# A change to a kernel

A Trainium2 kernel in Tile for eight cores. Each change is traced through the code before it is run; then its result is given, and at the end why.

## The inputs

From the reference program:

~~~python
kernel_name = 'mk_prb_d1_jaxref_r8_a4a056'
~~~

The reference program's inputs, by name, type and shape, before any split over the cores:

~~~text
L0_attn_residual: bfloat16 [32, 256, 128]
L0_attn_W_Q: bfloat16 [16, 128, 64]
L0_attn_W_K: bfloat16 [16, 128, 64]
L0_attn_W_V: bfloat16 [16, 128, 64]
L0_attn_W_O: bfloat16 [1024, 128]
L0_attn_b_Q: bfloat16 [16, 64]
L0_attn_b_K: bfloat16 [16, 64]
L0_attn_b_V: bfloat16 [16, 64]
L0_attn_b_O: bfloat16 [128]
L0_ffn_Wq: bfloat16 [128, 128]
L0_ffn_routers: bfloat16 [255, 128]
L0_ffn_leaf_keys: bfloat16 [256, 128]
L0_ffn_leaf_values: bfloat16 [256, 128]
L0_ffn_Wout_w: bfloat16 [128, 128]
L0_ffn_Wout_b: bfloat16 [128]
~~~

## The kernel

This version passes the check below.

~~~python
import numpy as np
import concourse.tile as tile
from concourse import bass, mybir
from concourse.libnrt import get_dma_mask_from_physical, logical_to_physical_core_id
F32 = mybir.dt.float32
BF = mybir.dt.bfloat16
ALU = mybir.AluOpType
ACTF = mybir.ActivationFunctionType
ET = mybir.EngineType
NB = 4
NT = 8
NG = 8
def input_shard_spec():
    return {"L0_attn_residual": (("core_a", "core_b", "hbm"), None, None)}
def kernel(tc, ins, outs):
    nc = tc.nc
    out = outs[0]
    x_d = ins["L0_attn_residual"]
    from contextlib import ExitStack
    st = ExitStack()
    with st:
        const = st.enter_context(tc.tile_pool(name="const", bufs=1))
        work = st.enter_context(tc.tile_pool(name="work", bufs=2))
        ps_s = st.enter_context(tc.tile_pool(name="ps_s", bufs=2, space=bass.MemoryType.PSUM))
        ps_m = st.enter_context(tc.tile_pool(name="ps_m", bufs=4, space=bass.MemoryType.PSUM))
        def misc(dt=F32):
            return ps_m.tile([128, 512 if dt == F32 else 1024], dt, name="m", tag="m")
        x_sb = const.tile([128, NT, 128], BF, name="x_sb")
        xv = x_d.rearrange("b (s p) m -> p (b s) m", p=128)
        wq = const.tile([128, 16, 64], BF, name="wq")
        wk = const.tile([128, 16, 64], BF, name="wk")
        wv = const.tile([128, 16, 64], BF, name="wv")
        wo = const.tile([128, NG, 128], BF, name="wo")
        bias_in = const.tile([24, 128], BF, name="bias_in")
        rout = const.tile([128, 2, 128], BF, name="rout")
        fwq = const.tile([128, 128], BF, name="fwq")
        lv_in = const.tile([128, 2, 128], BF, name="lv_in")
        wout_in = const.tile([128, 128], BF, name="wout_in")
        brow = const.tile([1, 2, 128], BF, name="brow")
        wqd = ins["L0_attn_W_Q"].rearrange("h m d -> m h d")
        wkd = ins["L0_attn_W_K"].rearrange("h m d -> m h d")
        wvd = ins["L0_attn_W_V"].rearrange("h m d -> m h d")
        r_d = ins["L0_ffn_routers"]
        def bload(eng, i, n):
            eng.dma_start(out=bias_in[8 * i:8 * i + 8, :], in_=ins[n].rearrange("(g t) d -> g (t d)", t=2))
        nc.vector.memset(rout[:, 1, :], 0.0)
        nc.sync.dma_start(out=x_sb[:, 0:2, :], in_=xv[:, 0:2, :])
        bload(nc.scalar, 0, "L0_attn_b_Q")
        bload(nc.scalar, 1, "L0_attn_b_K")
        bload(nc.scalar, 2, "L0_attn_b_V")
        nc.sync.dma_start(out=wq[:, 0:8, :], in_=wqd[:, 0:8, :])
        nc.scalar.dma_start(out=wk[:, 0:8, :], in_=wkd[:, 0:8, :])
        nc.sync.dma_start(out=wv[:, 0:8, :], in_=wvd[:, 0:8, :])
        nc.sync.dma_start(out=wv[:, 8:16, :], in_=wvd[:, 8:16, :])
        nc.sync.dma_start(out=x_sb[:, 2:4, :], in_=xv[:, 2:4, :])
        nc.sync.dma_start(out=wq[:, 8:16, :], in_=wqd[:, 8:16, :])
        nc.sync.dma_start(out=wk[:, 8:16, :], in_=wkd[:, 8:16, :])
        nc.sync.dma_start(out=rout[:, 0, :], in_=r_d[0:128, :])
        nc.sync.dma_start(out=rout[0:127, 1, :], in_=r_d[128:255, :])
        nc.sync.dma_start(out=fwq[:], in_=ins["L0_ffn_Wq"][:, :])
        nc.sync.dma_start(out=lv_in[:], in_=ins["L0_ffn_leaf_values"].rearrange("(i two) d -> i two d", two=2))
        nc.sync.dma_start(out=wout_in[:], in_=ins["L0_ffn_Wout_w"][:, :])
        nc.sync.dma_start(out=wo[:], in_=ins["L0_attn_W_O"].rearrange("(g p) m -> p g m", p=128))
        nc.sync.dma_start(out=brow[:, 0, :], in_=ins["L0_attn_b_O"][:].unsqueeze(0))
        nc.sync.dma_start(out=brow[:, 1, :], in_=ins["L0_ffn_Wout_b"][:].unsqueeze(0))
        nc.sync.dma_start(out=x_sb[:, 4:8, :], in_=xv[:, 4:8, :])
        ident = const.tile([128, 128], BF, name="ident")
        nc.gpsimd.memset(ident[:], 0.0)
        nc.gpsimd.affine_select(out=ident[:], in_=ident[:], pattern=[[-1, 128]],
                                compare_op=ALU.not_equal, fill=1.0, base=0, channel_multiplier=1)
        ones = const.tile([128, 512], BF, name="ones")
        nc.vector.memset(ones[:], 1.0)
        v_sb = const.tile([128, NT, 16, 65], BF, name="v_sb")
        nc.vector.memset(v_sb[:, :, :, 64:65], 1.0)
        mhalf = const.tile([128, 2], F32, name="mhalf")
        nc.vector.memset(mhalf[:], -0.5)
        def warm(n):
            for _ in range(n):
                pm = misc()
                nc.tensor.matmul(pm[:], ones[:, 0:128], ones[:], start=True, stop=True)
        xn = const.tile([128, NT, 128], BF, name="xn")
        xnT = const.tile([128, NT, 128], BF, name="xnT")
        stats = const.tile([128, NT, 6], F32, name="stats")
        mv = const.tile([128, NT, 2], F32, name="mv")
        rstd = const.tile([128, NT], F32, name="rstd")
        def ln_stats(b, eng):
            sl = slice(2 * b, 2 * b + 2)
            for t in range(2 * b, 2 * b + 2):
                nc.vector.bn_stats(out=stats[:, t, :], in_=x_sb[:, t, :])
            for t in range(2 * b, 2 * b + 2):
                nc.vector.bn_aggr(out=mv[:, t, :], in_=stats[:, t, :])
            nc.vector.tensor_scalar(out=rstd[:, sl], in0=mv[:, sl, 1], scalar1=1e-5, scalar2=None, op0=ALU.add)
            nc.gpsimd.tensor_tensor(out=rstd[:, sl], in0=rstd[:, sl], in1=mhalf[:], op=ALU.pow)
            for t in range(2 * b, 2 * b + 2):
                eng.tensor_scalar(out=xn[:, t, :], in0=x_sb[:, t, :], scalar1=mv[:, t, 0:1],
                                  scalar2=rstd[:, t:t + 1], op0=ALU.subtract, op1=ALU.mult)
        def ln_T(b):
            sl = slice(2 * b, 2 * b + 2)
            pt = misc(BF)
            for i, t in enumerate(range(2 * b, 2 * b + 2)):
                nc.tensor.transpose(pt[:, i * 128:(i + 1) * 128], xn[:, t, :], ident[:])
            nc.vector.tensor_copy(out=xnT[:, sl, :], in_=pt[:, 0:256].rearrange("p (t m) -> p t m", t=2))
        biasT = const.tile([128, 24], F32, name="biasT")
        bvT = const.tile([128, NG], BF, name="bvT")
        def prep_bias():
            pt = misc(BF)
            nc.tensor.transpose(pt[:, 0:24], bias_in[:], ident[0:24, 0:24])
            nc.vector.tensor_copy(out=biasT[:], in_=pt[:, 0:24])
            nc.vector.tensor_copy(out=bvT[:], in_=pt[:, 16:24])
        rT = const.tile([128, 256], BF, name="rT")
        RT = const.tile([128, 256], BF, name="RT")
        lvT = const.tile([128, 2, 128], BF, name="lvT")
        woutT = const.tile([128, 2, 128], BF, name="woutT")
        LV = const.tile([128, 2, 128], BF, name="LV")
        xc = const.tile([128, NT, 128], F32, name="xc")
        bsum = const.tile([128, 128], F32, name="bsum")
        def prep_ffn():
            pt = misc(BF)
            for i in range(2):
                nc.tensor.transpose(pt[:, i * 128:(i + 1) * 128], rout[:, i, :], ident[:])
            nc.vector.tensor_copy(out=rT[:], in_=pt[:, 0:256])
            pm = misc()
            nc.tensor.matmul(pm[:, 0:256], fwq[:], rT[:], start=True, stop=True)
            nc.vector.tensor_copy(out=RT[:], in_=pm[:, 0:256])
        def prep_lv():
            pt = misc(BF)
            for i in range(2):
                nc.tensor.transpose(pt[:, i * 128:i * 128 + 128], lv_in[:, i, :], ident[:])
            nc.tensor.transpose(pt[:, 256:384], wout_in[:], ident[:])
            nc.scalar.copy(out=lvT[:], in_=pt[:, 0:256].rearrange("p (t m) -> p t m", t=2))
            nc.scalar.copy(out=woutT[:, 0, :], in_=pt[:, 256:384])
            nc.scalar.mul(out=woutT[:, 1, :], in_=pt[:, 256:384], mul=-1.0)
            pm = misc()
            nc.tensor.matmul(pm[:, 0:128], lvT[:, 0, :], woutT[:, 0, :], start=True, stop=True)
            nc.tensor.matmul(pm[:, 128:256], lvT[:, 1, :], woutT[:, 0, :], start=True, stop=False)
            nc.tensor.matmul(pm[:, 128:256], lvT[:, 0, :], woutT[:, 1, :], start=False, stop=True)
            nc.vector.tensor_copy(out=LV[:], in_=pm[:, 0:256].rearrange("p (t m) -> p t m", t=2))
        def prep_const():
            pm = misc()
            for g in range(NG):
                nc.tensor.matmul(pm[:, 0:128], bvT[:, g:g + 1].broadcast_to([128, 128]), wo[:, g, :],
                                 start=(g == 0), stop=False)
            nc.tensor.matmul(pm[:, 0:128], ones[0:1, 0:128], brow[:, 0, :], start=False, stop=False)
            nc.tensor.matmul(pm[:, 0:128], ones[0:1, 0:128], brow[:, 1, :], start=False, stop=True)
            nc.vector.tensor_copy(out=bsum[:], in_=pm[:, 0:128])
        def prep_xc(b):
            sl = slice(2 * b, 2 * b + 2)
            nc.gpsimd.tensor_tensor(out=xc[:, sl, :], in0=bsum[:].unsqueeze(1).broadcast_to([128, 2, 128]),
                                    in1=x_sb[:, sl, :], op=ALU.add)
        qkT = {}
        def stage_qk(b, g):
            pm = misc()
            rhs = xnT[:, 2 * b:2 * b + 2, :]
            nc.tensor.matmul(pm[:, 0:256], wq[:, 2 * g:2 * g + 2, :], rhs, start=True, stop=True)
            nc.tensor.matmul(pm[:, 256:512], wk[:, 2 * g:2 * g + 2, :], rhs, start=True, stop=True)
            t = work.tile([128, 2, 256], BF, name="qkT", tag="qkT", bufs=6)
            bias = biasT[:, 0:16].rearrange("p (w g) -> p w g", w=2)[:, :, g:g + 1].broadcast_to([128, 2, 256])
            nc.vector.tensor_tensor(out=t[:], in0=pm[:].rearrange("p (w n) -> p w n", w=2), in1=bias, op=ALU.add)
            qkT[b, g] = t
        def stage_v(b, c):
            hf, t = c // 2, 2 * b + c % 2
            pm = misc()
            nc.tensor.matmul(pm[:], xnT[:, t, :], wv[:, 8 * hf:8 * hf + 8, :], start=True, stop=True)
            nc.scalar.copy(out=v_sb[:, t, 8 * hf:8 * hf + 8, 0:64], in_=pm[:].rearrange("p (h d) -> p h d", h=8))
        pP = {}
        def stage_s(b, g):
            t = qkT.pop((b, g))
            s = ps_s.tile([128, 2, 512], F32, name="s", tag="s")
            for kt in range(2):
                for hd in range(2):
                    r = slice(64 * hd, 64 * hd + 64)
                    o = s[:, hd, 0:256] if kt == 0 else s[:, hd, 256:384]
                    nc.tensor.matmul(o, t[r, 1, kt * 128:kt * 128 + 128], t[r, 0, kt * 128:256], start=True, stop=True)
            p = work.tile([128, 2, 3, 128], BF, name="p", tag="p", bufs=5)
            nc.scalar.activation(out=p[:].rearrange("p h c q -> p h (c q)"), in_=s[:, :, 0:384], func=ACTF.Exp, scale=0.125)
            nc.gpsimd.affine_select(out=p[:, :, 0:3:2, :], in_=p[:, :, 0:3:2, :], pattern=[[0, 2], [0, 2], [1, 128]],
                                    compare_op=ALU.is_ge, fill=0.0, base=0, channel_multiplier=-1)
            pP[b, g] = p
        oN = {}
        def stage_o(b, g):
            o = misc()
            ov = o[:, 0:260].rearrange("p (t h c) -> p t h c", t=2, c=65)
            p = pP.pop((b, g))
            for hd in range(2):
                h = 2 * g + hd
                nc.tensor.matmul(ov[:, 0, hd, :], p[:, hd, 0, :], v_sb[:, 2 * b, h, :], start=True, stop=True)
                nc.tensor.matmul(ov[:, 1, hd, :], p[:, hd, 1, :], v_sb[:, 2 * b, h, :], start=True, stop=False)
                nc.tensor.matmul(ov[:, 1, hd, :], p[:, hd, 2, :], v_sb[:, 2 * b + 1, h, :], start=False, stop=True)
            r = work.tile([128, 2, 2], F32, name="r", tag="r", bufs=3)
            nc.vector.reciprocal(out=r[:], in_=ov[:, :, :, 64])
            on = work.tile([128, 2, 2, 64], BF, name="on", tag="on", bufs=5)
            nc.vector.tensor_tensor(out=on[:], in0=ov[:, :, :, 0:64],
                                    in1=r[:].unsqueeze(3).broadcast_to([128, 2, 2, 64]), op=ALU.mult)
            oN[b, g] = on
        oT = {}
        def stage_t(b, g4, eng):
            if b not in oT:
                oT[b] = work.tile([128, NG, 2, 128], BF, name="oT", tag="oT", bufs=2)
            pt = misc(BF)
            for pr in range(2):
                on = oN.pop((b, 2 * g4 + pr))
                for t in range(2):
                    c = (2 * pr + t) * 128
                    nc.tensor.transpose(pt[:, c:c + 128], on[:, t, :, :], ident[:])
            dst = oT[b][:, 2 * g4:2 * g4 + 2, :, :]
            src = pt[:, 0:512].rearrange("p (g t q) -> p g t q", g=2, t=2)
            if eng is nc.scalar:
                nc.scalar.copy(out=dst, in_=src)
            else:
                nc.vector.tensor_copy(out=dst, in_=src)
        gates = {}
        feat = {}
        def ffn_gate(hf, i):
            if hf not in gates:
                gates[hf] = work.tile([128, 4, 256], F32, name="gate", tag="gate", bufs=1)
            g = gates[hf]
            pm = misc()
            for j in range(2):
                nc.tensor.matmul(pm[:, j * 256:j * 256 + 256], xnT[:, 4 * hf + 2 * i + j, :], RT[:], start=True, stop=True)
            nc.scalar.activation(out=g[:, 2 * i:2 * i + 2, :], in_=pm[:].rearrange("p (t n) -> p t n", t=2),
                                 func=ACTF.Tanh, scale=0.5)
        def ffn_tree(hf):
            g = gates[hf]
            steps = []
            steps.append(lambda: nc.vector.tensor_scalar(out=g[:], in0=g[:], scalar1=0.5, scalar2=0.5, op0=ALU.mult, op1=ALU.add))
            lps = [work.tile([128, 4, 1 << l, 2], F32, name=f"lp{l}", tag=f"lp{l}", bufs=1) for l in range(6)]
            f = work.tile([128, 4, 2, 128], BF, name="feat", tag="feat", bufs=2)
            feat[hf] = f
            l0 = lps[0]
            steps.append(lambda: nc.gpsimd.tensor_copy(out=l0[:, :, :, 1], in_=g[:, :, 0:1]))
            steps.append(lambda: nc.gpsimd.tensor_scalar(out=l0[:, :, :, 0], in0=g[:, :, 0:1], scalar1=-1.0, scalar2=1.0,
                                                         op0=ALU.mult, op1=ALU.add))
            for l in range(1, 7):
                n = 1 << l
                cur = lps[l - 1][:].rearrange("p t n w -> p t (n w)")
                gl = g[:, :, n - 1:2 * n - 1]
                nx = lps[l][:] if l < 6 else f[:, :, 0, :].rearrange("p t (n w) -> p t n w", w=2)
                def mk(cur=cur, gl=gl, nx=nx):
                    nc.gpsimd.tensor_tensor(out=nx[:, :, :, 1], in0=cur, in1=gl, op=ALU.mult)
                def mk2(cur=cur, nx=nx):
                    nc.gpsimd.tensor_tensor(out=nx[:, :, :, 0], in0=cur, in1=nx[:, :, :, 1], op=ALU.subtract)
                steps += [mk, mk2]
            steps.append(lambda: nc.gpsimd.tensor_tensor(out=f[:, :, 1, :], in0=f[:, :, 0, :], in1=g[:, :, 127:255], op=ALU.mult))
            return steps
        fT = {}
        def ffn_t(b):
            f = feat[b // 2]
            pt = misc(BF)
            for t in range(2):
                for w in range(2):
                    c = (2 * t + w) * 128
                    nc.tensor.transpose(pt[:, c:c + 128], f[:, 2 * (b % 2) + t, w, :], ident[:])
            ft = work.tile([128, 2, 2, 128], BF, name="fT", tag="fT", bufs=2)
            nc.vector.tensor_copy(out=ft[:], in_=pt[:, 0:512].rearrange("p (t w q) -> p t w q", t=2, w=2))
            fT[b] = ft
        out_sb = const.tile([128, NT, 128], BF, name="out_sb")
        acc = {}
        def e_start(b, ng):
            acc[b] = [misc(), misc()] if b == NB - 1 else [misc()] * 2
            for t in range(2):
                o = acc[b][t][:, t * 128:t * 128 + 128]
                nc.tensor.matmul(o, fT[b][:, t, 0, :], LV[:, 0, :], start=True, stop=False)
                nc.tensor.matmul(o, fT[b][:, t, 1, :], LV[:, 1, :], start=False, stop=False)
                for g in range(ng):
                    nc.tensor.matmul(o, oT[b][:, g, t, :], wo[:, g, :], start=False, stop=(g == NG - 1))
        def e_finish(b, ng):
            for t in range(2):
                o = acc[b][t][:, t * 128:t * 128 + 128]
                for g in range(ng, NG):
                    nc.tensor.matmul(o, oT[b][:, g, t, :], wo[:, g, :], start=False, stop=(g == NG - 1))
            if b == NB - 1:
                for t in range(2):
                    nc.vector.tensor_tensor(out=out_sb[:, 2 * b + t, :], in0=acc[b][t][:, t * 128:t * 128 + 128],
                                            in1=xc[:, 2 * b + t, :], op=ALU.add)
            else:
                sl = slice(2 * b, 2 * b + 2)
                nc.vector.tensor_tensor(out=out_sb[:, sl, :], in0=acc[b][0][:, 0:256].rearrange("p (t m) -> p t m", t=2),
                                        in1=xc[:, sl, :], op=ALU.add)
        recv = const.tile([128, 7, NT, 128], BF, name="recv")
        cc = st.enter_context(tc.collective(replica_groups=[list(range(8))], shared_outs=[recv[:]], sems=4))
        ov = out.rearrange("(r b) (s p) m -> r b p s m", r=8, p=128)
        def nmask(src_l, dst_l):
            return bin(get_dma_mask_from_physical(logical_to_physical_core_id(src_l), logical_to_physical_core_id(dst_l))).count("1")
        def send(b):
            sl = slice(2 * b, 2 * b + 2)
            nc.sync.dma_start(out=ov[0, b], in_=out_sb[:, sl, :])
            for arm in tc.SwitchCoreId([ET.Pool, ET.SP], n=128):
                rank = arm.logical % 8
                root = logical_to_physical_core_id(arm.logical - rank)
                if rank == 0:
                    if b == 0:
                        cc.wait_entry_barrier(synchronizes=[recv[:]])
                    cc.wait_inc(cc.sems[b], sum(nmask(arm.logical + r, arm.logical) for r in range(1, 8)),
                                acquire=[recv[:, :, sl, :]])
                    for r in range(1, 8):
                        nc.sync.dma_start(out=ov[r, b], in_=recv[:, r - 1, sl, :])
                else:
                    mask = get_dma_mask_from_physical(logical_to_physical_core_id(arm.logical), root)
                    cc.remote_dma(recv[:, rank - 1, sl, :], out_sb[:, sl, :], remote_sem=cc.sems[b],
                                  pid=root % 8, routing_id=arm.pa.rid, dma_engine_mask=mask)
        NU = 4 * NB
        with tc.manual_schedule(engines={ET.PE, ET.Activation, ET.DVE, ET.Pool}):
            warm(8)
            prep_bias()
            ln_stats(0, nc.vector)
            ln_T(0)
            trees = {}
            for i in range(-2, NU + 1):
                if 0 <= i + 1 < NU:
                    b, g4 = divmod(i + 1, 4)
                    stage_s(b, 2 * g4)
                    stage_s(b, 2 * g4 + 1)
                if 0 <= i + 2 < NU:
                    b, g4 = divmod(i + 2, 4)
                    stage_qk(b, 2 * g4)
                    stage_qk(b, 2 * g4 + 1)
                if i == -1:
                    for c in range(4):
                        stage_v(0, c)
                if 0 <= i < NU - 4:
                    stage_v(i // 4 + 1, i % 4)
                if 0 <= i < NU:
                    b, g4 = divmod(i, 4)
                    stage_o(b, 2 * g4)
                    stage_o(b, 2 * g4 + 1)
                if i == NU:
                    pass
                if 0 <= i - 1 < NU:
                    b, g4 = divmod(i - 1, 4)
                    stage_t(b, g4, nc.scalar if g4 % 2 == 0 and i < NU else nc.vector)
                if i == -1:
                    ln_stats(1, nc.vector)
                    ln_T(1)
                if i == 1:
                    prep_ffn()
                    ffn_gate(0, 0)
                    ffn_gate(0, 1)
                    trees[0] = ffn_tree(0)
                    prep_const()
                    prep_xc(0)
                if i == 2:
                    ln_stats(2, nc.gpsimd)
                if i == 3:
                    ln_T(2)
                    prep_lv()
                    ln_stats(3, nc.gpsimd)
                if i == 4:
                    ln_T(3)
                if i == 6:
                    ffn_gate(1, 0)
                    ffn_gate(1, 1)
                    trees[1] = ffn_tree(1)
                if i in (3, 5, 7):
                    prep_xc((i - 1) // 2)
                if i in (1, 2, 3, 4):
                    for f in trees[0][4 * (i - 1):4 * i]:
                        f()
                if i in (6, 7, 8, 9):
                    for f in trees[1][4 * (i - 6):4 * (i - 5)]:
                        f()
                if i in (5, 9, 13):
                    b = (i - 5) // 4
                    ffn_t(b)
                    e_start(b, NG)
                    e_finish(b, NG)
                if i in (6, 10, 14):
                    send((i - 6) // 4)
                if i == NU - 1:
                    ffn_t(3)
                    e_start(3, 6)
                if i == NU:
                    e_finish(3, 6)
                    send(3)
~~~

## The check

Each version is built for the chip and then run in the instruction-level simulator with its race detector on. The run must end, and the outputs must be finite and agree with the reference within bounds. A version can fail by a data race, a semaphore race, a deadlock, NaN or inf, wrong values, a read of memory that it has not written, or a refusal by the build. The simulator fills memory that was never written with NaN and refuses most reads of bytes that still belong to an earlier tile. Tile gives a tile its slot at its first write; tiles of one tag take their slots in the order in which the code first writes them, while other ready work may be reordered; a deadlock over slots is found when the kernel is built.

## Change 1, to the kernel above

~~~diff
--- before.py
+++ after.py
@@ -83,7 +83,7 @@
         stats = const.tile([128, NT, 6], F32, name="stats")
         mv = const.tile([128, NT, 2], F32, name="mv")
         rstd = const.tile([128, NT], F32, name="rstd")
-        def ln_stats(b, eng):
+        def ln_stats(b):
             sl = slice(2 * b, 2 * b + 2)
             for t in range(2 * b, 2 * b + 2):
                 nc.vector.bn_stats(out=stats[:, t, :], in_=x_sb[:, t, :])
@@ -91,9 +91,10 @@
                 nc.vector.bn_aggr(out=mv[:, t, :], in_=stats[:, t, :])
             nc.vector.tensor_scalar(out=rstd[:, sl], in0=mv[:, sl, 1], scalar1=1e-5, scalar2=None, op0=ALU.add)
             nc.gpsimd.tensor_tensor(out=rstd[:, sl], in0=rstd[:, sl], in1=mhalf[:], op=ALU.pow)
+        def ln_norm(b):
             for t in range(2 * b, 2 * b + 2):
-                eng.tensor_scalar(out=xn[:, t, :], in0=x_sb[:, t, :], scalar1=mv[:, t, 0:1],
-                                  scalar2=rstd[:, t:t + 1], op0=ALU.subtract, op1=ALU.mult)
+                nc.vector.tensor_scalar(out=xn[:, t, :], in0=x_sb[:, t, :], scalar1=mv[:, t, 0:1],
+                                        scalar2=rstd[:, t:t + 1], op0=ALU.subtract, op1=ALU.mult)
         def ln_T(b):
             sl = slice(2 * b, 2 * b + 2)
             pt = misc(BF)
@@ -109,32 +110,31 @@
             nc.vector.tensor_copy(out=bvT[:], in_=pt[:, 16:24])
         rT = const.tile([128, 256], BF, name="rT")
         RT = const.tile([128, 256], BF, name="RT")
-        lvT = const.tile([128, 2, 128], BF, name="lvT")
-        woutT = const.tile([128, 2, 128], BF, name="woutT")
+        lwT = const.tile([128, 3, 128], BF, name="lwT")
         LV = const.tile([128, 2, 128], BF, name="LV")
         xc = const.tile([128, NT, 128], F32, name="xc")
         bsum = const.tile([128, 128], F32, name="bsum")
-        def prep_ffn():
+        def prep_r1():
             pt = misc(BF)
             for i in range(2):
                 nc.tensor.transpose(pt[:, i * 128:(i + 1) * 128], rout[:, i, :], ident[:])
             nc.vector.tensor_copy(out=rT[:], in_=pt[:, 0:256])
+        def prep_r2():
             pm = misc()
             nc.tensor.matmul(pm[:, 0:256], fwq[:], rT[:], start=True, stop=True)
-            nc.vector.tensor_copy(out=RT[:], in_=pm[:, 0:256])
-        def prep_lv():
+            nc.scalar.copy(out=RT[:], in_=pm[:, 0:256])
+        def prep_l1():
             pt = misc(BF)
             for i in range(2):
                 nc.tensor.transpose(pt[:, i * 128:i * 128 + 128], lv_in[:, i, :], ident[:])
             nc.tensor.transpose(pt[:, 256:384], wout_in[:], ident[:])
-            nc.scalar.copy(out=lvT[:], in_=pt[:, 0:256].rearrange("p (t m) -> p t m", t=2))
-            nc.scalar.copy(out=woutT[:, 0, :], in_=pt[:, 256:384])
-            nc.scalar.mul(out=woutT[:, 1, :], in_=pt[:, 256:384], mul=-1.0)
-            pm = misc()
-            nc.tensor.matmul(pm[:, 0:128], lvT[:, 0, :], woutT[:, 0, :], start=True, stop=True)
-            nc.tensor.matmul(pm[:, 128:256], lvT[:, 1, :], woutT[:, 0, :], start=True, stop=False)
-            nc.tensor.matmul(pm[:, 128:256], lvT[:, 0, :], woutT[:, 1, :], start=False, stop=True)
-            nc.vector.tensor_copy(out=LV[:], in_=pm[:, 0:256].rearrange("p (t m) -> p t m", t=2))
+            nc.vector.tensor_copy(out=lwT[:], in_=pt[:, 0:384].rearrange("p (t m) -> p t m", t=3))
+        def prep_l2():
+            nc.gpsimd.tensor_tensor(out=lwT[:, 1, :], in0=lwT[:, 1, :], in1=lwT[:, 0, :], op=ALU.subtract)
+            pm = misc()
+            for i in range(2):
+                nc.tensor.matmul(pm[:, i * 128:i * 128 + 128], lwT[:, i, :], lwT[:, 2, :], start=True, stop=True)
+            nc.scalar.copy(out=LV[:], in_=pm[:, 0:256].rearrange("p (t m) -> p t m", t=2))
         def prep_const():
             pm = misc()
             for g in range(NG):
@@ -148,11 +148,18 @@
             nc.gpsimd.tensor_tensor(out=xc[:, sl, :], in0=bsum[:].unsqueeze(1).broadcast_to([128, 2, 128]),
                                     in1=x_sb[:, sl, :], op=ALU.add)
         qkT = {}
+        qkP = {}
+        vP = {}
+        sP = {}
+        tP = {}
         def stage_qk(b, g):
             pm = misc()
             rhs = xnT[:, 2 * b:2 * b + 2, :]
             nc.tensor.matmul(pm[:, 0:256], wq[:, 2 * g:2 * g + 2, :], rhs, start=True, stop=True)
             nc.tensor.matmul(pm[:, 256:512], wk[:, 2 * g:2 * g + 2, :], rhs, start=True, stop=True)
+            qkP[b, g] = pm
+        def evac_qk(b, g):
+            pm = qkP.pop((b, g))
             t = work.tile([128, 2, 256], BF, name="qkT", tag="qkT", bufs=6)
             bias = biasT[:, 0:16].rearrange("p (w g) -> p w g", w=2)[:, :, g:g + 1].broadcast_to([128, 2, 256])
             nc.vector.tensor_tensor(out=t[:], in0=pm[:].rearrange("p (w n) -> p w n", w=2), in1=bias, op=ALU.add)
@@ -161,6 +168,10 @@
             hf, t = c // 2, 2 * b + c % 2
             pm = misc()
             nc.tensor.matmul(pm[:], xnT[:, t, :], wv[:, 8 * hf:8 * hf + 8, :], start=True, stop=True)
+            vP[b, c] = pm
+        def evac_v(b, c):
+            hf, t = c // 2, 2 * b + c % 2
+            pm = vP.pop((b, c))
             nc.scalar.copy(out=v_sb[:, t, 8 * hf:8 * hf + 8, 0:64], in_=pm[:].rearrange("p (h d) -> p h d", h=8))
         pP = {}
         def stage_s(b, g):
@@ -171,12 +182,16 @@
                     r = slice(64 * hd, 64 * hd + 64)
                     o = s[:, hd, 0:256] if kt == 0 else s[:, hd, 256:384]
                     nc.tensor.matmul(o, t[r, 1, kt * 128:kt * 128 + 128], t[r, 0, kt * 128:256], start=True, stop=True)
-            p = work.tile([128, 2, 3, 128], BF, name="p", tag="p", bufs=5)
+            sP[b, g] = s
+        def stage_p(b, g):
+            s = sP.pop((b, g))
+            p = work.tile([128, 2, 3, 128], BF, name="p", tag="p", bufs=6)
             nc.scalar.activation(out=p[:].rearrange("p h c q -> p h (c q)"), in_=s[:, :, 0:384], func=ACTF.Exp, scale=0.125)
             nc.gpsimd.affine_select(out=p[:, :, 0:3:2, :], in_=p[:, :, 0:3:2, :], pattern=[[0, 2], [0, 2], [1, 128]],
                                     compare_op=ALU.is_ge, fill=0.0, base=0, channel_multiplier=-1)
             pP[b, g] = p
         oN = {}
+        oP = {}
         def stage_o(b, g):
             o = misc()
             ov = o[:, 0:260].rearrange("p (t h c) -> p t h c", t=2, c=65)
@@ -186,22 +201,30 @@
                 nc.tensor.matmul(ov[:, 0, hd, :], p[:, hd, 0, :], v_sb[:, 2 * b, h, :], start=True, stop=True)
                 nc.tensor.matmul(ov[:, 1, hd, :], p[:, hd, 1, :], v_sb[:, 2 * b, h, :], start=True, stop=False)
                 nc.tensor.matmul(ov[:, 1, hd, :], p[:, hd, 2, :], v_sb[:, 2 * b + 1, h, :], start=False, stop=True)
-            r = work.tile([128, 2, 2], F32, name="r", tag="r", bufs=3)
-            nc.vector.reciprocal(out=r[:], in_=ov[:, :, :, 64])
-            on = work.tile([128, 2, 2, 64], BF, name="on", tag="on", bufs=5)
-            nc.vector.tensor_tensor(out=on[:], in0=ov[:, :, :, 0:64],
-                                    in1=r[:].unsqueeze(3).broadcast_to([128, 2, 2, 64]), op=ALU.mult)
-            oN[b, g] = on
+            oP[b, g] = ov
+        def stage_n(b, gs):
+            rs = {}
+            for g in gs:
+                rs[g] = work.tile([128, 2, 2], F32, name="r", tag="r", bufs=4)
+                nc.vector.reciprocal(out=rs[g][:], in_=oP[b, g][:, :, :, 64])
+            for g in gs:
+                on = work.tile([128, 2, 2, 64], BF, name="on", tag="on", bufs=6)
+                nc.vector.tensor_tensor(out=on[:], in0=oP.pop((b, g))[:, :, :, 0:64],
+                                        in1=rs[g][:].unsqueeze(3).broadcast_to([128, 2, 2, 64]), op=ALU.mult)
+                oN[b, g] = on
         oT = {}
-        def stage_t(b, g4, eng):
+        def stage_t(b, g4):
             if b not in oT:
-                oT[b] = work.tile([128, NG, 2, 128], BF, name="oT", tag="oT", bufs=2)
+                oT[b] = work.tile([128, NG, 2, 128], BF, name="oT", tag="oT", bufs=3)
             pt = misc(BF)
             for pr in range(2):
                 on = oN.pop((b, 2 * g4 + pr))
                 for t in range(2):
                     c = (2 * pr + t) * 128
                     nc.tensor.transpose(pt[:, c:c + 128], on[:, t, :, :], ident[:])
+            tP[b, g4] = pt
+        def evac_t(b, g4, eng):
+            pt = tP.pop((b, g4))
             dst = oT[b][:, 2 * g4:2 * g4 + 2, :, :]
             src = pt[:, 0:512].rearrange("p (g t q) -> p g t q", g=2, t=2)
             if eng is nc.scalar:
@@ -212,7 +235,7 @@
         feat = {}
         def ffn_gate(hf, i):
             if hf not in gates:
-                gates[hf] = work.tile([128, 4, 256], F32, name="gate", tag="gate", bufs=1)
+                gates[hf] = work.tile([128, 4, 256], F32, name="gate", tag="gate", bufs=2)
             g = gates[hf]
             pm = misc()
             for j in range(2):
@@ -243,6 +266,7 @@
             steps.append(lambda: nc.gpsimd.tensor_tensor(out=f[:, :, 1, :], in0=f[:, :, 0, :], in1=g[:, :, 127:255], op=ALU.mult))
             return steps
         fT = {}
+        fP = {}
         def ffn_t(b):
             f = feat[b // 2]
             pt = misc(BF)
@@ -250,6 +274,9 @@
                 for w in range(2):
                     c = (2 * t + w) * 128
                     nc.tensor.transpose(pt[:, c:c + 128], f[:, 2 * (b % 2) + t, w, :], ident[:])
+            fP[b] = pt
+        def evac_f(b):
+            pt = fP.pop(b)
             ft = work.tile([128, 2, 2, 128], BF, name="fT", tag="fT", bufs=2)
             nc.vector.tensor_copy(out=ft[:], in_=pt[:, 0:512].rearrange("p (t w q) -> p t w q", t=2, w=2))
             fT[b] = ft
@@ -299,75 +326,84 @@
                     cc.remote_dma(recv[:, rank - 1, sl, :], out_sb[:, sl, :], remote_sem=cc.sems[b],
                                   pid=root % 8, routing_id=arm.pa.rid, dma_engine_mask=mask)
         NU = 4 * NB
+        extra = {}
+        def at(i, *fs):
+            extra.setdefault(i, []).extend(fs)
+        trees = {}
+        def tree(hf, lo, hi):
+            if hf not in trees:
+                trees[hf] = ffn_tree(hf)
+            for f in trees[hf][lo:hi]:
+                f()
+        def ft(b):
+            ffn_t(b)
+            evac_f(b)
+        def e_all(b):
+            e_start(b, NG)
+            e_finish(b, NG)
+        at(-1, lambda: ln_stats(1))
+        at(0, lambda: ln_norm(1), lambda: ln_T(1))
+        at(1, prep_r1, prep_l1)
+        at(2, prep_r2, prep_l2, lambda: ln_stats(2))
+        at(3, lambda: ln_norm(2), lambda: ffn_gate(0, 0), lambda: ln_T(2), prep_const)
+        at(4, lambda: ffn_gate(0, 1), lambda: tree(0, 0, 3), lambda: ln_stats(3))
+        at(5, lambda: tree(0, 3, 9), lambda: ln_norm(3), lambda: ln_T(3))
+        at(6, lambda: tree(0, 9, 11), lambda: ffn_gate(1, 0))
+        at(7, lambda: tree(0, 11, 13), lambda: ffn_gate(1, 1), lambda: prep_xc(0))
+        at(8, lambda: tree(0, 13, 16), lambda: tree(1, 0, 3))
+        at(9, lambda: tree(1, 3, 7), lambda: ft(0))
+        at(10, lambda: tree(1, 7, 10), lambda: e_all(0), lambda: prep_xc(1))
+        at(11, lambda: tree(1, 10, 12), lambda: ft(1))
+        at(12, lambda: tree(1, 12, 14), lambda: e_all(1), lambda: prep_xc(2), lambda: send(0))
+        at(13, lambda: tree(1, 14, 16), lambda: prep_xc(3))
+        at(14, lambda: send(1), lambda: ft(2))
+        at(15, lambda: e_all(2), lambda: ft(3), lambda: e_start(3, 6))
+        at(16, lambda: send(2), lambda: e_finish(3, 6), lambda: send(3))
+        ORDER = 's0 s1 e0 e1 q0 q1 Q0 Q1 v V o0 o1 n t T x'
+        def tok(i, k):
+            n = int(k[1]) if len(k) > 1 and k[1].isdigit() else 0
+            off = {"s": 1, "e": 1, "q": 2, "Q": 2, "o": 0, "n": 0, "t": -1, "T": -1, "v": 3, "V": 3, "x": 0}[k[0]]
+            if k == "x":
+                for f in extra.get(i, ()):
+                    f()
+                return
+            u = i + off - (1 if k[-1] == "-" else 0)
+            if not 0 <= u < NU:
+                return
+            b, g4 = divmod(u, 4)
+            g = 2 * g4 + n
+            if k[0] == "s":
+                stage_s(b, g)
+            elif k[0] == "e":
+                stage_p(b, g)
+            elif k[0] == "q":
+                stage_qk(b, g)
+            elif k[0] == "Q":
+                evac_qk(b, g)
+            elif k[0] == "o":
+                stage_o(b, g)
+            elif k[0] == "n":
+                stage_n(b, (2 * g4, 2 * g4 + 1))
+            elif k[0] == "t":
+                stage_t(b, g4)
+            elif k[0] == "T":
+                evac_t(b, g4, nc.scalar if g4 % 2 == 0 and u < NU - 1 else nc.vector)
+            elif k[0] == "v" and b > 0:
+                stage_v(b, g4)
+            elif k[0] == "V" and b > 0:
+                evac_v(b, g4)
         with tc.manual_schedule(engines={ET.PE, ET.Activation, ET.DVE, ET.Pool}):
+            ln_stats(0)
+            ln_norm(0)
             warm(8)
+            ln_T(0)
             prep_bias()
-            ln_stats(0, nc.vector)
-            ln_T(0)
-            trees = {}
             for i in range(-2, NU + 1):
-                if 0 <= i + 1 < NU:
-                    b, g4 = divmod(i + 1, 4)
-                    stage_s(b, 2 * g4)
-                    stage_s(b, 2 * g4 + 1)
-                if 0 <= i + 2 < NU:
-                    b, g4 = divmod(i + 2, 4)
-                    stage_qk(b, 2 * g4)
-                    stage_qk(b, 2 * g4 + 1)
-                if i == -1:
+                for k in ORDER.split():
+                    tok(i, k)
+                    if i == NU and k == "t" and "T-" in ORDER:
+                        tok(i, "T")
+                if i == -2:
                     for c in range(4):
                         stage_v(0, c)
-                if 0 <= i < NU - 4:
-                    stage_v(i // 4 + 1, i % 4)
-                if 0 <= i < NU:
-                    b, g4 = divmod(i, 4)
-                    stage_o(b, 2 * g4)
-                    stage_o(b, 2 * g4 + 1)
-                if i == NU:
-                    pass
-                if 0 <= i - 1 < NU:
-                    b, g4 = divmod(i - 1, 4)
-                    stage_t(b, g4, nc.scalar if g4 % 2 == 0 and i < NU else nc.vector)
-                if i == -1:
-                    ln_stats(1, nc.vector)
-                    ln_T(1)
-                if i == 1:
-                    prep_ffn()
-                    ffn_gate(0, 0)
-                    ffn_gate(0, 1)
-                    trees[0] = ffn_tree(0)
-                    prep_const()
-                    prep_xc(0)
-                if i == 2:
-                    ln_stats(2, nc.gpsimd)
-                if i == 3:
-                    ln_T(2)
-                    prep_lv()
-                    ln_stats(3, nc.gpsimd)
-                if i == 4:
-                    ln_T(3)
-                if i == 6:
-                    ffn_gate(1, 0)
-                    ffn_gate(1, 1)
-                    trees[1] = ffn_tree(1)
-                if i in (3, 5, 7):
-                    prep_xc((i - 1) // 2)
-                if i in (1, 2, 3, 4):
-                    for f in trees[0][4 * (i - 1):4 * i]:
-                        f()
-                if i in (6, 7, 8, 9):
-                    for f in trees[1][4 * (i - 6):4 * (i - 5)]:
-                        f()
-                if i in (5, 9, 13):
-                    b = (i - 5) // 4
-                    ffn_t(b)
-                    e_start(b, NG)
-                    e_finish(b, NG)
-                if i in (6, 10, 14):
-                    send((i - 6) // 4)
-                if i == NU - 1:
-                    ffn_t(3)
-                    e_start(3, 6)
-                if i == NU:
-                    e_finish(3, 6)
-                    send(3)
+                        evac_v(0, c)
~~~

### Trace

1. Hunks in order.
- `ln_stats` loses its normalise loop, which becomes `ln_norm` on VectorE (`xn`).
- `lvT`/`woutT` become `lwT` [128,3,128]. The preps split into `prep_r1/r2/l1/l2`, and the `RT` and `LV` evacuations go to ScalarE.
- `stage_qk`, `stage_v`, `stage_s`, `stage_o`, `stage_t` and `ffn_t` hand their PSUM tile through `qkP`, `vP`, `sP`, `oP`, `tP`, `fP` to separate evacuations.
- Buffer counts: `p` 5→6, `r` 3→4, `on` 5→6, `oT` 2→3, `gate` 1→2.
- The main loop becomes the token string `ORDER` plus an `extra` table. Sends move to i=12, 14, 16, 16.

2. Can tag `m` (4 slots, one bank each) deadlock? Under `manual_schedule` the four compute engines keep the written order. The question is whether a fifth live tile's first write comes before the evacuation of the first.
- i=-2: `q0 q1` take two, `Q0 Q1` free them. Then `stage_v(0,c)` and `evac_v(0,c)` alternate one at a time.
- i=5: q takes two, freed by Q; v one, freed by V; o0 and o1 two, freed by `n`; t one, freed by T. The extras hold one each. The maximum is two.
- i=15: `e_all(2)` and `ft(3)` each finish, then `e_start(3, 6)` holds two. At i=16, s, q, v and o are out of range; t for u=15 takes a third, T frees it, and `e_finish` frees the last two.
At most three are live, so every slot wait points back to an evacuation written earlier or, for the slots of the `warm` tiles, to a matmul written earlier. No cycle over `m`.

3. Tag `s`: two slots of [128,2,512] F32, 4 KiB each, so two banks each; with `m` that makes 8 banks. `s0 s1` fill both, `e0 e1` read both before the next trip's `s0`. Closed.

4. SBUF tags.
- `qkT`: Q writes u=i+2 after s consumed u=i+1, so about two are live against 6.
- `p`: e writes u=i+1 while u=i waits for o, four against 6.
- `on`: u=i and u=i-1, four against 6.
- `r`: two against 4.
- `oT[3]` is first written by T at i=13; `oT[0]` was last read by `e_all(0)` at i=10, and there are three slots anyway.
- `fT`: written at 9, 11, 14, 15; `fT[2]` takes the slot last read at 10, `fT[3]` the one last read at 12.
Growth is 4 KiB each for `gate` and `oT` plus small amounts; the listed tiles stay far below the limit.

5. Does any moved read precede its writer? First, `xnT`.
- b=0 is written by `ln_T(0)` before the loop; `prep_bias` follows it, ahead of the first `Q0`.
- b=1: `ln_stats(1)` at -1, `ln_norm(1)` and `ln_T(1)` at 0. First readers: v with u=4 at i=1, q with u=4 at i=2.
- b=2: `ln_T(2)` at 3, v with u=8 at i=5.
- b=3: `ln_T(3)` at 5, v with u=12 at i=9; gate (1,1) at 7.
All written earlier. The v token skips b=0 by `b > 0`, and those four chunks are done at i=-2.

6. `v_sb` for o: at i=4, o reads b=1 heads 0 to 3, the half written by c=0 and 1 at i=1, 2. At i=6, heads 8 to 11 need c=2, 3, written at i=3, 4. For b=3, c=0..3 come at i=9..12, and o starts at 12 after V. Closed.

7. FFN.
- `rT` and `lwT` at 1, `RT` and `LV` at 2, gate (0,0) at 3, (0,1) at 4, then the tree's scaling step.
- Tree slices 0-3-9-11-13-16 and 0-3-7-10-12-14-16 cover all 16 steps once.
- `trees[1]` is built at 8 after tree 0's last slice, so the one-buffer `lp` tags are finished with before reuse.
- `ft(0)` at 9 reads `feat[0]` finished at 8; `ft(2)` at 14 reads `feat[1]` finished at 13.

8. Is `LV` still the same quantity? `lwT` holds lv0ᵀ, lv1ᵀ, woutᵀ. `in0=lwT[:, 1, :], in1=lwT[:, 0, :], op=ALU.subtract` gives lv1−lv0, so the products are lv0·woutᵀ and (lv1−lv0)·woutᵀ, as the three old matmuls gave. The extra bf16 rounding of the difference is of the size of the rounding already taken in `LV`. The Pool operands are all SBUF, which matters because the Trainium skill (PSUM page) bars GpSimd from PSUM; `pt` and `pm` are read by VectorE and ScalarE only. The in-place form reads and writes the same partitions, so no Q7 core crosses into another's.

9. PSUM accumulation: can a later `start=True` break an open group? The Trainium skill (PSUM page) says such a matmul clears the written bits of the whole bank over its quadrants.
- `stage_o`: each head closes its t=1 pair before the next start.
- `prep_l2`: both products are single matmuls.
- `e_start(b, NG)` for b<3: the t=0 group ends with g=7 before t=1 starts.
- For b=3 the groups stay open across trips but have separate tiles, so separate banks.
No partial sum is lost.

10. Output. `e_all(0)` at 10 reads `oT[0]`, whose last T (u=3) ran at i=4. `e_start(3, 6)` at 15 reads g 0..5; T for u=14 in that same trip precedes `x`. g 6 and 7 come from T at 16 before `e_finish(3, 6)`. `bsum` is made at 3; `prep_xc` at 7, 10, 12, 13 precedes the adds at 10, 12, 15, 16.

11. Sends. `send(0)` at 12, `send(1)` at 14, `send(2)` and `send(3)` at 16 each follow the add that writes their slice, and each has its own `cc.sems[b]`. `send(2)` stands before `e_finish(3, 6)`: could rank 0 stall in a cycle? Its wait needs other ranks' b=2 data, whose adds at 15 and sends precede anything that depends on rank 0, save the entry barrier, whose explicit `cc.wait_entry_barrier` call on rank 0 remains in the b=0 send. Increment counts are untouched. No cycle.

12. Names: `tok` passes `stage_t(b, g4)` and `evac_t` with its engine; `"T-"` is absent from `ORDER`; the lambdas carry constants; the local `ft` in `evac_f` does not touch the function `ft`. `oP` keeps a view of the same tile, indexed as before. `stage_n` has one PSUM input per instruction.

13. Weighing: the riskiest new access is the pair of `acc[3]` tiles held open from i=15 into i=16 beside the t tile. It is closed by the three-of-four slot count and by T preceding `x`. The subtraction in bf16 is a small numerical change. No fault was found; the forecast is a pass.

Verdict before the run: it passes the check (chance of passing: 90 in 100).

### Result

The version passed the check.

## Why change 1 passed

A near version deadlocked:

~~~text
concourse.bass_interp.DeadlockException: Deadlock detected!
Tile gate_736 (needed by I-740, InstActivation from kernel.py::225) is waiting for a slot of tag 'gate' (without tag= or offset=, a tile's tag is its name) of pool 'work' (bufs=1); all of that tag's slots are held by gate_509.
Tile s_805 (needed by I-806, InstMatmult from kernel.py::172) is waiting for a slot of tag 's' (without tag= or offset=, a tile's tag is its name) of pool 'ps_s' (bufs=2); all of that tag's slots are held by s_741, s_749.
If the tiles on a line above must be live at the same time, raise bufs= for their tag or give some of them another tag.
[cut]
~~~

From that version to this one (the hunks that bear on the fault; 10 others are left out):

~~~diff
--- before.py
+++ after.py
@@ -218,5 +236,5 @@
         def ffn_gate(hf, i):
             if hf not in gates:
-                gates[hf] = work.tile([128, 4, 256], F32, name="gate", tag="gate", bufs=1)
+                gates[hf] = work.tile([128, 4, 256], F32, name="gate", tag="gate", bufs=2)
             g = gates[hf]
             pm = misc()
@@ -314,52 +336,74 @@
             for f in trees[hf][lo:hi]:
                 f()
+        def ft(b):
+            ffn_t(b)
+            evac_f(b)
         def e_all(b):
-            ffn_t(b)
             e_start(b, NG)
             e_finish(b, NG)
-        at(-1, lambda: ln_stats(1, nc.vector), lambda: ln_T(1))
+        at(-1, lambda: ln_stats(1))
+        at(0, lambda: ln_norm(1), lambda: ln_T(1))
         at(1, prep_r1, prep_l1)
-        at(2, prep_r2, prep_l2, lambda: ln_stats(2, nc.vector))
-        at(3, lambda: ffn_gate(0, 0), lambda: ln_T(2), prep_const)
-        at(4, lambda: ffn_gate(0, 1), lambda: tree(0, 0, 3), lambda: ln_stats(3, nc.vector))
-        at(5, lambda: tree(0, 3, 9), lambda: ln_T(3))
+        at(2, prep_r2, prep_l2, lambda: ln_stats(2))
+        at(3, lambda: ln_norm(2), lambda: ffn_gate(0, 0), lambda: ln_T(2), prep_const)
+        at(4, lambda: ffn_gate(0, 1), lambda: tree(0, 0, 3), lambda: ln_stats(3))
+        at(5, lambda: tree(0, 3, 9), lambda: ln_norm(3), lambda: ln_T(3))
         at(6, lambda: tree(0, 9, 11), lambda: ffn_gate(1, 0))
         at(7, lambda: tree(0, 11, 13), lambda: ffn_gate(1, 1), lambda: prep_xc(0))
         at(8, lambda: tree(0, 13, 16), lambda: tree(1, 0, 3))
-        at(9, lambda: tree(1, 3, 7), lambda: e_all(0))
-        at(10, lambda: tree(1, 7, 10), lambda: prep_xc(1))
-        at(11, lambda: tree(1, 10, 12), lambda: e_all(1), lambda: send(0))
-        at(12, lambda: tree(1, 12, 14), lambda: prep_xc(2))
-        at(13, lambda: tree(1, 14, 16), lambda: send(1), lambda: prep_xc(3))
-        at(14, lambda: e_all(2))
-        at(15, lambda: ffn_t(3), lambda: e_start(3, 6), lambda: send(2))
-        at(16, lambda: e_finish(3, 6), lambda: send(3))
+        at(9, lambda: tree(1, 3, 7), lambda: ft(0))
+        at(10, lambda: tree(1, 7, 10), lambda: e_all(0), lambda: prep_xc(1))
+        at(11, lambda: tree(1, 10, 12), lambda: ft(1))
+        at(12, lambda: tree(1, 12, 14), lambda: e_all(1), lambda: prep_xc(2), lambda: send(0))
+        at(13, lambda: tree(1, 14, 16), lambda: prep_xc(3))
+        at(14, lambda: send(1), lambda: ft(2))
+        at(15, lambda: e_all(2), lambda: ft(3), lambda: e_start(3, 6))
+        at(16, lambda: send(2), lambda: e_finish(3, 6), lambda: send(3))
+        ORDER = 's0 s1 e0 e1 q0 q1 Q0 Q1 v V o0 o1 n t T x'
+        def tok(i, k):
+            n = int(k[1]) if len(k) > 1 and k[1].isdigit() else 0
+            off = {"s": 1, "e": 1, "q": 2, "Q": 2, "o": 0, "n": 0, "t": -1, "T": -1, "v": 3, "V": 3, "x": 0}[k[0]]
+            if k == "x":
+                for f in extra.get(i, ()):
+                    f()
+                return
+            u = i + off - (1 if k[-1] == "-" else 0)
+            if not 0 <= u < NU:
+                return
+            b, g4 = divmod(u, 4)
+            g = 2 * g4 + n
+            if k[0] == "s":
+                stage_s(b, g)
+            elif k[0] == "e":
+                stage_p(b, g)
+            elif k[0] == "q":
+                stage_qk(b, g)
+            elif k[0] == "Q":
+                evac_qk(b, g)
+            elif k[0] == "o":
+                stage_o(b, g)
+            elif k[0] == "n":
+                stage_n(b, (2 * g4, 2 * g4 + 1))
+            elif k[0] == "t":
+                stage_t(b, g4)
+            elif k[0] == "T":
+                evac_t(b, g4, nc.scalar if g4 % 2 == 0 and u < NU - 1 else nc.vector)
+            elif k[0] == "v" and b > 0:
+                stage_v(b, g4)
+            elif k[0] == "V" and b > 0:
+                evac_v(b, g4)
         with tc.manual_schedule(engines={ET.PE, ET.Activation, ET.DVE, ET.Pool}):
+            ln_stats(0)
+            ln_norm(0)
             warm(8)
+            ln_T(0)
             prep_bias()
-            ln_stats(0, nc.vector)
-            ln_T(0)
             for i in range(-2, NU + 1):
-                if 0 <= i + 1 < NU:
-                    b, g4 = divmod(i + 1, 4)
-                    stage_s(b, 2 * g4)
-                    stage_s(b, 2 * g4 + 1)
-                if 0 <= i + 2 < NU:
-                    b, g4 = divmod(i + 2, 4)
-                    stage_qk(b, 2 * g4)
-                    stage_qk(b, 2 * g4 + 1)
-                if i == -1:
+                for k in ORDER.split():
+                    tok(i, k)
+                    if i == NU and k == "t" and "T-" in ORDER:
+                        tok(i, "T")
+                if i == -2:
                     for c in range(4):
                         stage_v(0, c)
-                if 0 <= i < NU - 4:
-                    stage_v(i // 4 + 1, i % 4)
-                if 0 <= i < NU:
-                    b, g4 = divmod(i, 4)
-                    stage_o(b, 2 * g4)
-                    stage_o(b, 2 * g4 + 1)
-                    stage_n(b, (2 * g4, 2 * g4 + 1))
-                if 0 <= i - 1 < NU:
-                    b, g4 = divmod(i - 1, 4)
-                    stage_t(b, g4, nc.scalar if i < NU else nc.vector)
-                for f in extra.get(i, ()):
-                    f()
+                        evac_v(0, c)
~~~

The easiest place to break was tag `gate`. `ffn_gate(1, 0)` runs at i=6, but `gates[0]` is still read by `tree(0, 11, 13)` at 7 and by `tree(0, 13, 16)` at 8, whose last step multiplies by `g[:, :, 127:255]`. The gates of both halves (two batches each) must therefore be live at once, and `bufs=2` in `ffn_gate` lets them.

The near version has the same trips 6 to 8 for gates and tree 0, but `bufs=1`. Its message names gate_736, needed by the activation I-740, waiting on gate_509. The likely cycle follows from the written order. The Tanh stands on ScalarE ahead of trip 7's Exps; Pool's `affine_select` needs those Exps and stands ahead of the remaining tree 0 steps, which alone release gate_509. s_741 and s_749 then stay held because their Exps are stuck, so s_805 waits too.

The deciding rule, from the message and the code: under `manual_schedule` a tile's first write cannot wait on a release that itself needs work standing behind that write on the same engine. Other engines do run past the waiting write, as s_741 and s_749 show, so a later place in the written order is not by itself a deadlock. The original kernel lived with `bufs=1` because tree 0 ended at i=4, before `ffn_gate(1, 0)` at i=6.

On a chip. No chip run of this version is shown, and a pass in the simulator leaves that open.

The trace in hindsight. The pass was reached, but the deciding line was not tested. Step 4 gives `gate` only a size ("4 KiB each"), and step 7 checks the single-buffer `lp` tags but never compares gate 1's first write at 6 with tree 0's last read at 8.

Step 13 is false in "the riskiest new access is the pair of `acc[3]` tiles": the kernel before the change already ran `e_start(3, 6)` at i=15 and `stage_t` before `e_finish(3, 6)` at i=16.

Steps 2, 3, 5, 6, 9 and 10 recount correctly. The result settles for the simulator the doubts on slots, rounding and sends. In step 11, the announced count delays the later accesses to `recv`, and `cc.wait_inc` itself holds no engine by default.

To carry over. When a hand-ordered schedule spreads a tile's readers over later trips, compare its last read with the next first write of the same tag, and check that `bufs` covers the overlap.
